# A change to a kernel

A Trainium2 kernel in raw Bass. Each change is traced through the code before it is run; then its result is given, and at the end why.

## The inputs

From the reference program:

~~~python
kernel_name = 'mk_metaformer_d4_conv_nhwc256_r4_f9f41d'
~~~

The reference program's inputs, by name, type and shape:

~~~text
x: float32 [2, 16, 16, 64]
L0_conv_in_proj_w: float32 [64, 256]
L0_conv_conv_w: float32 [128, 128, 3, 3]
L0_conv_conv_b: float32 [128]
L0_conv_xproj_w: float32 [192, 128]
L0_conv_dt_w: float32 [4, 128, 16]
L0_conv_dt_b: float32 [4, 128]
L0_conv_A_logs: float32 [4, 128, 16]
L0_conv_Ds: float32 [4, 128]
L0_conv_out_proj_w: float32 [128, 64]
L0_ffn_Wr: float32 [64, 8]
L0_ffn_br: float32 [8]
L0_ffn_ln_g: float32 [8, 64]
L0_ffn_ln_b: float32 [8, 64]
L0_ffn_W1: float32 [8, 64, 256]
L0_ffn_b1: float32 [8, 256]
L0_ffn_W2: float32 [8, 256, 64]
L0_ffn_b2: float32 [8, 64]
L1_conv_qkv_w: float32 [192, 64]
L1_conv_qkv_b: float32 [192]
L1_conv_proj_w: float32 [64, 64]
L1_conv_proj_b: float32 [64]
L1_conv_rpb: float32 [8, 13, 13]
L1_ffn_Wg: float32 [64, 8]
L1_ffn_bg: float32 [8]
L1_ffn_W1: float32 [8, 64, 256]
L1_ffn_b1: float32 [8, 256]
L1_ffn_W2: float32 [8, 256, 64]
L1_ffn_b2: float32 [8, 64]
L2_conv_W1: float32 [64, 16]
L2_conv_b1: float32 [16]
L2_conv_W2: float32 [16, 36]
L2_conv_b2: float32 [36]
L2_ffn_gate_w: float32 [64, 8]
L2_ffn_gate_b: float32 [8]
L2_ffn_w1: float32 [8, 64, 256]
L2_ffn_b1: float32 [8, 256]
L2_ffn_w2: float32 [8, 256, 64]
L2_ffn_b2: float32 [8, 64]
L3_conv_W: float32 [64, 64]
L3_ffn_gate_w: float32 [64, 16]
L3_ffn_gate_b: float32 [16]
L3_ffn_w1: float32 [16, 64, 128]
L3_ffn_w2: float32 [16, 64, 128]
L3_ffn_w3: float32 [16, 128, 64]
~~~

## The kernel

This version passes the check below. Parts that the changes do not touch are left out, as marked.

~~~python
from contextlib import ExitStack
import concourse.bass as bass
from concourse import mybir
import numpy as np
ALU = mybir.AluOpType
ACT = mybir.ActivationFunctionType
F32 = mybir.dt.float32
BF16 = mybir.dt.bfloat16
X_AXIS = mybir.AxisListType.X
P = 128
BATCH, SIDE, CH = 2, 16, 64
TOKENS = BATCH * SIDE * SIDE
TB = TOKENS // P
HALVES = P // CH
BANK = 512
BIG = 1.0e30
FLT_MAX = 3.4028234663852886e38
INNER, STATE, RANK, DIRS = 128, 16, 16, 4
# ... lines 19 to 25 left out
HC_SLOTS = 4
PAD = SIDE + 2
HEADS, HEAD_CH, WIN = 8, 8, 7
KEY_ROWS = 11
KEYS = KEY_ROWS * SIDE
# ... lines 31 to 37 stand in the diff
E_OF = [8, 8, 8, 16]
LN_OF_FFN = [1, 3, 5, 7]
EPS = [1e-6, 1e-5, 1e-6, 1e-5, 1e-6, 1e-5, 1e-6, 1e-5]
RING = 8
W1_CHUNKS = [(1, 0), (2, 0), (3, 0), (3, 2048)]
# ... lines 43 to 46 left out
def build(nc, d, out):
    ctx = ExitStack()
    with ctx:
        def sb(name, shape, dt=F32):
            return ctx.enter_context(nc.sbuf_tensor(name, shape, dt))
        def sem(name):
            return ctx.enter_context(nc.semaphore(name))
        ps = ctx.enter_context(nc.psum_tensor("ps", [P, 8, BANK], F32))
        def bank(i):
            return ps[:, i, :]
# ... lines 57 to 62 left out
        def k32(name):
            o, n = C32_AT[name]
            return c32[:, o:o + n]
# ... lines 66 to 68 left out
        ident, anti, stack_i = k32("ident"), k32("anti"), k32("stack_i")
        to_scan, anti_to_scan = k32("to_scan"), k32("anti_to_scan")
        state_sum = k32("state_sum").rearrange("p (m c) -> p m c", c=32)
        tap_sum = k32("tap_sum").rearrange("p (r c) -> p r c", c=CH)
        window = k32("window").rearrange("p (q k) -> p q k", k=KEYS)
        ident16, tri16, ones16 = k16("ident"), k16("tri"), k16("ones")
# ... lines 75 to 81 stand in the diff
        def col(name, i=0):
            o = COLS_AT[name][0] + i
            return cols[:, o:o + 1]
        def colv(name):
            o, n = COLS_AT[name]
            return cols[:, o:o + n]
        def row(name):
            o, n = ROWS_AT[name]
            return rows[:, o:o + n]
        x = sb("x", [P, 9, TB, CH])
        xn = sb("xn", [P, TB, HALVES * CH])
        xt = sb("xt", [P, TOKENS])
# ... lines 94 to 100 left out
        aexp = sb("aexp", [P, 64])
        aneg = sb("aneg", [P, 64])
        w_out = sb("w_out", [P, CH])
        idle = sb("idle", [P, 512], BF16)
        log_from, log_at = sb("log_from", [P, 1]), sb("log_at", [P, 1])
# ... lines 106 to 112 stand in the diff
        w_i1 = sb("w_i1", [P, INV_HID])
        w_i2 = sb("w_i2", [P, 5, P])
        w_pt = sb("w_pt", [P, CH])
        arena = sb("arena", [P, ARENA])
        def view(at, n):
            return arena[:, at:at + n]
# ... lines 119 to 135 left out
        z_ = [view(25088, 512)] + [sb(f"z_{k}", [P, 512])[:] for k in range(1, DIRS)]
        z1 = [view(30720, 512)] + [sb(f"z1_{k}", [P, 512])[:] for k in range(1, DIRS)]
        zmax = view(14848, 2048).rearrange("p (k l) -> p k l", k=DIRS)
        zmin = [view(16896, 512)] + [xn.rearrange("p t c -> p (t c)"), xt[:], sb("zmin_3", [P, 512])[:]]
# ... lines 140 to 146 left out
        w1_parts = {1: [view(o, 1024).bitcast(BF16) for o in (11264, 12288)],
                    2: [view(o, 1024).bitcast(BF16) for o in (13312, 14336)],
                    3: [view(o, 2048).bitcast(BF16) for o in (15360, 17408)]}
        stage = view(29320, 2048)
# ... lines 151 to 161 stand in the diff
        ih = view(23176, 512)
        prod = view(23688, 5 * 512).rearrange("p (r l) -> p r l", r=5)
        lg = sb("lg", [P, 64]); dl = sb("dl", [P, 64]); c1 = sb("c1", [P, 64]); oh1 = sb("oh1", [P, 64])
        d2 = sb("d2", [P, 64]); g2 = sb("g2", [P, 64]); c2 = sb("c2", [P, 64]); oh2 = sb("oh2", [P, 64])
        ex = sb("ex", [P, 64]); ww = sb("ww", [P, 64]); wr1 = sb("wr1", [P, 64]); wr2 = sb("wr2", [P, 64])
        m1 = sb("m1", [P, TB]); i1 = sb("i1", [P, TB]); m2 = sb("m2", [P, TB]); i2 = sb("i2", [P, TB])
        th = sb("th", [P, TB]); wa = sb("wa", [P, TB]); wc = sb("wc", [P, TB])
        oh16 = sb("oh16", [P, 32], BF16)
        wp = sb("wp", [P, TB, 48], BF16)
# ... lines 171 to 177 stand in the diff
        xt_padded, w_i2_padded = sem("xt_padded"), sem("w_i2_padded")
        xt_ps, xt_sb, resid = sem("xt_ps"), [sem("xt_sb_act"), sem("xt_sb_dve")], sem("resid")
        zeroed = sem("zeroed")
        zmax_ready, square_ready, log_at_ready = sem("zmax_ready"), sem("square_ready"), sem("log_at_ready")
        half_c1_set = sem("half_c1_set")
        prep_ps, fdt_ps, aexp_ready, aneg_ready = sem("prep_ps"), sem("fdt_ps"), sem("aexp_ready"), sem("aneg_ready")
        fdt_sb, bias_seen, w1_scaled = sem("fdt_sb"), sem("bias_seen"), sem("w1_scaled")
        xi_ps, z_ps, xp_ready, conv_ps, u0_ready = sem("xi_ps"), sem("z_ps"), sem("xp_ready"), sem("conv_ps"), sem("u0_ready")
        zs_ready = sem("zs_ready")
        rev_ps, u_ready, dts_ps, delta_ready = sem("rev_ps"), sem("u_ready"), sem("dts_ps"), sem("delta_ready")
        delta_u_ready, rest_ready = [sem("delta_u_dve"), sem("delta_u_pool")], sem("rest_ready")
        abs_ready, z_ready, log_ready, z1_ready = sem("abs_ready"), sem("z_ready"), sem("log_ready"), sem("z1_ready")
        w_staged, w_rest, w_split = sem("w_staged"), sem("w_rest"), sem("w_split")
        x_rest_ready, x_last_ready, x_twice = sem("x_rest_ready"), sem("x_last_ready"), sem("x_twice")
        zmin_ready, u_back_ready = sem("zmin_ready"), sem("u_back_ready")
        b1f_ready, hc_last = sem("b1f_ready"), sem("hc_last")
        lost_ready, log1p_ready, relu_ready = sem("lost_ready"), [sem("log1p_dve"), sem("log1p_pool")], sem("relu_ready")
        stacked = [sem("stacked0"), sem("stacked1")]
        bc_ps, bc_sb, diag_ready = sem("bc_ps"), sem("bc_sb"), sem("diag_ready")
        dspread, uspread, exp_done = sem("dspread"), sem("uspread"), sem("exp_done")
        mul_done, scan_done, hc_done, sum_done = sem("mul_done"), sem("scan_done"), sem("hc_done"), sem("sum_done")
        gated_ready, proj_ps = sem("gated_ready"), sem("proj_ps")
        logits, gap, gap_act, w_ready, wt_ps, wt_sb = (sem(n) for n in ("logits", "gap", "gap_act", "w_ready", "wt_ps", "wt_sb"))
        hid_ps, hid_ready, y_ready, wb_ps, wb_sb, comb = (sem(n) for n in ("hid_ps", "hid_ready", "y_ready", "wb_ps", "wb_sb", "comb"))
        acc_ready, out_ps, gate_ready = sem("acc_ready"), sem("out_ps"), sem("gate_ready")
        oh_ready, count_ps = sem("oh_ready"), sem("count_ps")
        bias_ready = sem("bias_ready")
        qk_ps, v_ps, q_sb, k_sb, v_sb = (sem(n) for n in ("qk_ps", "v_ps", "q_sb", "k_sb", "v_sb"))
        score, masked, negmax, prob, pt_ps, pt_sb, pv = (sem(n) for n in ("score", "masked", "negmax", "prob", "pt_ps", "pt_sb", "pv"))
        inverse, normed, apr_ps = (sem(n) for n in ("inverse", "normed", "apr_ps"))
        at_sb = [sem("at_sb_dve"), sem("at_sb_act")]
        ih_ps, ih_sb, pad_ready, wq_ps, prod_ready, inv_ps = (sem(n) for n in ("ih_ps", "ih_sb", "pad_ready", "wq_ps", "prod_ready", "inv_ps"))
        stored = sem("stored")
        block = ctx.enter_context(nc.Block())
        def high(v2d):
            return v2d.bitcast(BF16).rearrange("p (l two) -> p l two", two=2)[:, :, 1]
        def tiles(v, n=TB):
            return v.rearrange("p (t e) -> p t e", t=n)
        def spread_last(v, n):
# ... lines 217 to 231 stand in the diff
            return v.rearrange("p (b h w) -> p b h w", b=2, h=SIDE)
        def delta_u(eng, k):
            if k:
                eng.wait_ge(u_ready, 1)
                eng.wait_ge(u_back_ready, 2)
            eng.wait_ge(delta_ready, k + 1)
            eng.tensor_tensor(dd[:, k, 1], dd[:, k, 0], u[:, k], ALU.mult).then_inc(u_made(k)[0], 1)
        def u_made(k):
            return delta_u_ready[k // 2], k % 2 + 1
        def lost(eng, k):
            eng.wait_ge(z1_ready, k + 1)
            eng.tensor_tensor(z1[k], zmax[:, k], z1[k], ALU.subtract).then_inc(lost_ready, 1)
        def log1p(eng, k):
            on = int(k > 0)
            eng.wait_ge(lost_ready, k + 1)
            eng.wait_ge(log_ready, k + 1)
            eng.tensor_tensor(z1[k], z1[k], dd[:, k, 1], ALU.add).then_inc(log1p_ready[on], 1)
        pair_tiles = [[(2 * (i % 2) + s, (i % PAIRS_PER_DIR) // 2) for s in range(2)] for i in range(PAIRS)]
        @block.sync
        def _(sp):
            def get(name, dst, src):
                sp.dma_start(dst, src).then_inc(load[name], 16)
# ... lines 254 to 265 left out
            def stack(k):
                if k == 1:
                    sp.wait_ge(lost_ready, DIRS)
                    sp.wait_ge(log_ready, DIRS)
                if k >= 2:
                    sp.wait_ge(dspread, 2 * PAIRS_PER_DIR * (k - 1))
                    sp.wait_ge(uspread, PAIRS_PER_DIR * (k - 1))
                for part in range(PARTS):
                    if part == 0:
                        sp.wait_ge(*u_made(k))
                    else:
                        sp.wait_ge(rest_ready, 2 * k + part)
                    src = dd[:, k] if part == 0 else res[:, k % 2, part - 1]
                    sp.dma_start(stk[32 * part:32 * part + 32, k % 2], src).then_inc(stacked[k % 2], 16)
# ... lines 280 to 282 left out
            stack(0)
            get("w2_0", w2[0], d["w2_0"])
            get("rpb", bias[:], d["rpb"])
            stack(1)
            get("w_qk", w_qk[:], d["w_qk"])
            get("w_v", w_v[:], d["w_v"])
            get("w_pr", w_pr[:], d["w_pr"])
            stack(2)
# ... lines 291 to 294 left out
            stack(3)
# ... lines 296 to 307 left out
        def _(pool):
# ... lines 309 to 314 left out
            pool.memset(xt[:], 0.0).then_inc(xt_padded, 1)
            pool.memset(xp, 0.0).then_inc(zeroed, 1)
            pool.memset(da.rearrange("p b s (i l) -> p (b s i) l", l=SEQ)[:, :, 0:1], 0.0).then_inc(zeroed, 1)
            pool.memset(log_from[:], LOG_FROM).then_inc(zeroed, 1)
# ... lines 319 to 322 left out
            pool.memset(w1[0:CH, :], 0.0).then_inc(zeroed, 1)
# ... lines 324 to 328 left out
            for i in range(PAIRS - HC_ON_DVE):
# ... lines 330 to 338 left out
                pool.tensor_tensor(hc[:, i % HC_SLOTS], states[i % 4], c_all, ALU.mult).then_inc(hc_done, 1)
# ... lines 340 to 354 left out
            for q in range(2):
                outside = window[:, q].unsqueeze(1).to_broadcast([P, HEADS, KEYS])
                pool.tensor_tensor(bias[:, q], bias[:, q], outside, ALU.add).then_inc(bias_ready, 1)
# ... lines 358 to 360 left out
            pool.memset(view(22528, 2 * PAD * PAD), 0.0).then_inc(zeroed, 1)
            pool.memset(ih, 1.0).then_inc(zeroed, 1)
            pool.wait_ge(zeroed, 6)
            pool.memset(view(26248, 2048)[0:KEY_HALF], 0.0).then_inc(zeroed, 1)
            pool.wait_ge(zeroed, 7)
            for n in range(2, 8):
# ... lines 367 to 371 left out
                if n == 2:
                    for h in range(HEADS):
                        pool.wait_ge(inverse, h + 1)
                        w = pr[:, TB * (h % 4):TB * (h % 4) + TB]
                        pool.tensor_tensor(w, w, spread_last(rrec[:, TB * h:TB * h + TB], KEYS), ALU.mult).then_inc(normed, 1)
        @block.scalar
        def _(act):
            act.wait_ge(xt_padded, 1)
            def turned(n):
                m = P if n % 2 else CH
                act.wait_ge(xt_ps, 2 * n + 1)
                act.activation(xt[0:m, 0:SEQ], turn_bank(n, 0)[0:m, 0:SEQ], ACT.Copy).then_inc(xt_sb[0], 1)
                if n in (3, 5, 7):
                    act.activation(x_last[CH:P, 0:SEQ], turn_bank(n, 0)[CH:P, 0:SEQ], ACT.Copy).then_inc(x_twice, 1)
                    act.wait_ge(xt_sb[1], n + 1)
                    act.activation(x_last[CH:P, SEQ:], turn_bank(n, 1)[CH:P, 0:SEQ], ACT.Copy).then_inc(x_twice, 1)
# ... lines 388 to 393 left out
            act.activation(u[:, 0], bank(3), ACT.Silu, bias=col("conv_b")).then_inc(u0_ready, 1)
            act.preload_act_table_set("natural_log_exp_and_others")
            act.wait_ge(zeroed, 3)
            act.activation(log_at[:], log_from[:], ACT.Ln, bias=1.0).then_inc(log_at_ready, 1)
            def bc_copy(q):
# ... lines 399 to 401 left out
                act.activation(bc[:, q // 2, q % 2], bank(7), ACT.Copy).then_inc(bc_sb, 1)
            def log_of(k):
                act.wait_ge(zmax_ready, k + 1)
                act.activation(dd[:, k, 1], zmax[:, k], ACT.Ln, bias=1.0).then_inc(log_ready, 1)
            def square(k):
                act.wait_ge(zmin_ready, k + 1)
                act.activation(z_[k], zmin[k], ACT.Square, bias=half_c1[:]).then_inc(square_ready, 1)
            for k in range(DIRS):
                act.wait_ge(dts_ps, k + 1)
                act.activation(dd[:, k, 1], bank(k), ACT.Abs, bias=col("dt_b", k)).then_inc(abs_ready, 1)
                act.wait_ge(abs_ready, k + 1)
                act.activation(z_[k], dd[:, k, 1], ACT.Exp, scale=-1.0).then_inc(z_ready, 1)
                act.activation(dd[:, k, 0], bank(k), ACT.Relu, bias=col("dt_b", k)).then_inc(relu_ready, 1)
                if k == 0:
                    log_of(0)
                if k == 1:
# ... lines 418 to 421 left out
                    act.activation(aneg[:], aexp[:], ACT.Copy, scale=-1.0).then_inc(aneg_ready, 1)
            act.wait_ge(rev_ps, 1)
            act.activation(u[:, 1], bank(5), ACT.Copy).then_inc(u_back_ready, 1)
            act.activation(grid(u[:, 3]), columns_first(bank(5)), ACT.Copy).then_inc(u_back_ready, 1)
# ... lines 426 to 429 left out
            for i in range(PAIRS):
                k, ii = divmod(i, PAIRS_PER_DIR)
                if i == 0:
                    act.wait_ge(aneg_ready, 1)
                    act.wait_ge(zeroed, 2)
                if i >= 2:
                    act.wait_ge(scan_done, i - 1)
                for s, (g, m) in enumerate(pair_tiles[i]):
                    act.wait_ge(dspread, 2 * i + s + 1)
                    q = 16 * k + PER_GROUP * g + m
                    act.activation(da[:, i % 2, s].rearrange("p (b l) -> p b l", b=2)[:, :, 1:SEQ],
                                   bank(s).rearrange("p (b l) -> p b l", b=2)[:, :, 1:SEQ],
                                   ACT.Exp, scale=aneg[:, q:q + 1]).then_inc(exp_done, 1)
# ... lines 443 to 446 left out
            def weight_split(c, step):
                f, first = W1_CHUNKS[c]
                act.wait_ge(w_rest, 2 * c + step + 1)
                act.activation(w1_parts[f][step][:, first:first + 2048], high(stage), ACT.Copy).then_inc(w_split, 1)
            def experts(f, func):
                base, base_w = 16 * f, 4 * f
                for j in range(16):
# ... lines 454 to 458 left out
                    b1 = b1f[:, blk:blk + 1] if f == 0 else col(f"b1_{f}", blk)
                    act.activation(hid[:, j % RING], bank(1 + j % 4), func, bias=b1).then_inc(hid_ready, 1)
# ... lines 461 to 467 left out
                    if j == 2 and f < 2:
                        act.wait_ge(gap, f + 1)
                        act.activation(th[:], m2[:], ACT.Tanh, scale=-0.5).then_inc(gap_act, 1)
# ... lines 471 to 473 left out
            def weight_copy(base_w, p):
                act.wait_ge(wb_ps, base_w + p + 1)
                act.activation(wb[:, p], bank(7), ACT.Copy).then_inc(wb_sb, 1)
            act.wait_ge(bias_seen, 1)
            for e in range(8):
                o = w1[CH:P, 2 * e * P:(2 * e + 2) * P]
                last = act.activation(o, o, ACT.Copy, scale=col("ln_g", e)[CH:P])
            last.then_inc(w1_scaled, 1)
            act.preload_act_table(ACT.Gelu)
            turned(1)
            act.wait_ge(b1f_ready, 1)
# ... lines 485 to 495 stand in the diff
                    act.wait_ge(pt_ps, 2 * (h - 4) + 2)
# ... lines 497 to 506 stand in the diff
            experts(1, ACT.Gelu)
            act.preload_act_table(ACT.Exp)
            turned(4)
            act.wait_ge(zeroed, 6)
            act.wait_ge(xt_sb[0], 5)
            act.wait_ge(xt_sb[1], 5)
            act.activation(xpp[0:CH, :, 1:SIDE + 1, 1:SIDE + 1],
                           xt[0:CH].rearrange("p (b h w) -> p b h w", b=2, h=SIDE), ACT.Copy).then_inc(pad_ready, 1)
            act.wait_ge(ih_ps, 1)
            act.activation(ih[0:INV_HID], bank(1)[0:INV_HID], ACT.Identity,
                           bias=col("b_i1")[0:INV_HID]).then_inc(ih_sb, 1)
# ... lines 518 to 525 left out
            for j in range(16):
# ... lines 527 to 530 left out
                if j == 2:
                    act.wait_ge(gap, 4)
                    act.activation(th[:], m2[:], ACT.Tanh, scale=-0.5).then_inc(gap_act, 1)
# ... lines 534 to 538 left out
        def _(pe):
# ... lines 540 to 569 left out
            pe.matmul(bank(1), w_in[:, 0:INNER], xt[:], start=True, stop=True).then_inc(xi_ps, 1)
            pe.matmul(bank(2), w_in[:, INNER:], xt[:], start=True, stop=True).then_inc(z_ps, 1)
# ... lines 572 to 600 left out
            pe.wait_ge(zeroed, 4)
# ... lines 602 to 654 left out
            def experts(f):
# ... lines 656 to 671 left out
                def products(wanted):
                    for part in range(PARTS):
# ... lines 674 to 678 left out
                        for b, blk in wanted:
                            last = pe.matmul(bank(b), w1_parts[f][part // 2][:, blk * P:(blk + 1) * P],
                                             high((xt[:], x_rest, x_last)[part]), start=(part == 0), stop=(part == PARTS - 1),
                                             skip_group_check=True)
                            if part == PARTS - 1 and (f < 3 or blk >= 16):
                                last.then_inc(hid_ps, 1)
                def hidden(p):
# ... lines 686 to 691 left out
                    for q in range(per):
                        j = per * p + q
                        if f < 3:
# ... lines 695 to 699 left out
                            else:
                                pe.matmul(bank(1 + j % 4), w1[:, blk * P:(blk + 1) * P], xt[:], start=True, stop=True)\
# ... lines 702 to 706 left out
                def down(p, between=False):
# ... lines 708 to 711 left out
                    for q in range(per):
# ... lines 713 to 718 left out
                        last = pe.matmul(ps[o:o + CH, 5 + p % 2, :], w2[f][:, blk], hid[:, j % RING],
                                         start=(q < 2), stop=(q >= per - 2), skip_group_check=True)
# ... lines 721 to 752 left out
                for t in range(TB):
                    pe.matmul(bank(0)[:, t * CH:(t + 1) * CH], acc[:, t * P:(t + 1) * P], stack_i,
                              start=(t == 0), stop=False, skip_group_check=True)
                pe.wait_ge(comb, base_w + pairs)
                for t in range(TB):
                    last = pe.matmul(bank(0)[:, t * CH:(t + 1) * CH], tmp[:, (pairs - 1) % 2, t * P:(t + 1) * P], stack_i,
                                     start=False, stop=(t == TB - 1), skip_group_check=True)
                last.then_inc(out_ps, 1)
            experts(0)
# ... lines 762 to 787 stand in the diff
                    if h:
                        pe.wait_ge(pt_sb[g], h)
                    for w in range(2):
                        for kb in range(2):
                            o = (2 * w + kb) * P
# ... lines 793 to 821 stand in the diff
                    last = pe.matmul(bank(1)[:, t * CH:(t + 1) * CH], at[:, a, t * P:(t + 1) * P], w_pr[:, a],
                                     start=(a == 0 and t == 0), stop=(a == 1 and t == TB - 1), skip_group_check=True)
            last.then_inc(apr_ps, 1)
            experts(1)
# ... lines 826 to 828 left out
            pe.matmul(bank(1)[0:INV_HID], w_i1[:], xt[:], start=True, stop=True).then_inc(ih_ps, 1)
# ... lines 830 to 834 left out
            for r in range(5):
                pe.wait_ge(prod_ready, r + 1)
                m = P if r < 4 else CH
                for t in range(TB):
                    last = pe.matmul(bank(7)[:, t * CH:(t + 1) * CH], prod[0:m, r, t * P:(t + 1) * P], tap_sum[0:m, r],
                                     start=(r == 0 and t == 0), stop=(r == 4 and t == TB - 1), skip_group_check=True)
# ... lines 841 to 845 left out
            for t in range(TB):
                last = pe.matmul(bank(1)[:, t * CH:(t + 1) * CH], xt[:, t * P:(t + 1) * P], w_pt[:], start=True, stop=True)
# ... lines 848 to 850 left out
        def _(dve):
# ... lines 852 to 860 left out
            def norm(n):
                src = x[:, n]
# ... lines 863 to 866 left out
                for t in range(TB):
                    mark(dve.bn_stats(stats[:, t], src[:, t]))
# ... lines 869 to 872 left out
                if n == 1:
                    link(dve.tensor_scalar(ve[:, 0], mv[:, :, 1], EPS[n], None, ALU.add))
                    link(dve.reciprocal(sq[:], ve[:, 0]))
                    link(dve.tensor_tensor(sq[:], sq[:], mv[:, :, 1], ALU.mult))
                    dve.tensor_scalar(ve[:, 1], sq[:], EPS[1], None, ALU.add).then_inc(var_ready, 1)
                else:
                    dve.tensor_scalar(ve[:, 0], mv[:, :, 1], EPS[n], None, ALU.add).then_inc(var_ready, 1)
                dve.wait_ge(rstd_ready, n + 1)
                if n == 1:
                    link(dve.tensor_tensor(rstd[:, 1], rstd[:, 0], rstd[:, 1], ALU.mult))
                for t in range(TB):
                    w = 2 if n in (3, 5, 7) else 1
                    last = dve.tensor_scalar(xn[:, t, 0:w * CH].rearrange("p (w c) -> p w c", c=CH),
                                             src[:, t].unsqueeze(1).to_broadcast([P, w, CH]),
                                             mv[:, t, 0:1], rstd[:, 0, t:t + 1], ALU.subtract, ALU.mult)
                    if n == 1:
                        last = dve.tensor_scalar(xn[:, t, CH:P], src[:, t], mv[:, t, 0:1], rstd[:, 1, t:t + 1],
                                                 ALU.subtract, ALU.mult)
# ... lines 891 to 893 left out
                dve.tensor_copy(xt[0:m, SEQ:], turn_bank(n, 1)[0:m, 0:SEQ]).then_inc(xt_sb[1], 1)
            norm(0)
            dve.wait_ge(zeroed, 1)
# ... lines 897 to 912 left out
            def part(k, r):
# ... lines 914 to 919 left out
                src = (dd[:, k] if r == 0 else res[:, k % 2, 0]).rearrange("p v l -> p (v l)")
                dve.tensor_tensor(res[:, k % 2, r].rearrange("p v l -> p (v l)"), src, high(src), ALU.subtract)\
                   .then_inc(rest_ready, 1)
            def bounded(k):
                dve.wait_ge(z_ready, k + 1)
                dve.tensor_scalar(zmax[:, k], z_[k], LOG_FROM, None, ALU.max).then_inc(zmax_ready, 1)
                dve.tensor_scalar(zmin[k], z_[k], LOG_FROM, None, ALU.min).then_inc(zmin_ready, 1)
                dve.wait_ge(zmax_ready, k + 1)
                dve.tensor_scalar(z1[k], zmax[:, k], 1.0, -1.0, ALU.add, ALU.add).then_inc(z1_ready, 1)
# ... lines 929 to 939 left out
            def delta(k):
# ... lines 941 to 945 left out
                dve.scalar_tensor_tensor(out=dd[:, k, 0], in0=z_[k], scalar=LOG_C2, in1=z1[k],
                                         op0=ALU.mult, op1=ALU.add).then_inc(delta_ready, 1)
# ... lines 948 to 957 left out
            dve.tensor_tensor(b1f[:], bank(4)[:, 0:16], colv("b1_0"), ALU.add).then_inc(b1f_ready, 1)
            def times_b(i):
# ... lines 960 to 965 left out
                dve.tensor_tensor(states[i % 4], ps[:, 2 + 2 * (i % 2):4 + 2 * (i % 2), :], b_all, ALU.mult).then_inc(mul_done, 1)
            times_b(0)
            for i in range(PAIRS):
# ... lines 969 to 974 left out
                dve.tensor_tensor_scan(h,
                                       da[:, i % 2].rearrange("p s l -> p (s l)"),
                                       h,
                                       0.0, ALU.mult, ALU.add).then_inc(scan_done, 1)
# ... lines 979 to 992 left out
            for i in range(PAIRS - HC_ON_DVE, PAIRS):
                dve.wait_ge(scan_done, i + 1)
                dve.wait_ge(sum_done, (i - HC_SLOTS) // 2 + 1)
                dve.tensor_tensor(hc[:, i % HC_SLOTS], states[i % 4], c_all, ALU.mult).then_inc(hc_last, 1)
            dve.wait_ge(sum_done, PAIRS // 2)
            dve.wait_ge(zs_ready, 1)
            dve.tensor_tensor(gated, bank(6), zs, ALU.mult).then_inc(gated_ready, 1)
            def add(n, src, sem_, count):
# ... lines 1001 to 1004 left out
            def split_input(f):
                dve.wait_ge(xt_sb[0], LN_OF_FFN[f] + 1)
                dve.wait_ge(xt_sb[1], LN_OF_FFN[f] + 1)
                dve.tensor_tensor(x_rest, xt[:], high(xt[:]), ALU.subtract).then_inc(x_rest_ready, 1)
# ... lines 1009 to 1014 left out
            def router(f):
# ... lines 1016 to 1019 left out
                link(dve.tensor_tensor(lg[:, 0:n], bank(7)[:, 0:n], row(f"br_{f}"), ALU.add))
                link(dve.tensor_reduce(m1[:], tiles(lg[:, 0:n]), X_AXIS, ALU.max))
                link(dve.tensor_tensor(tiles(dl[:, 0:n]), tiles(lg[:, 0:n]), spread_last(m1[:], e_n), ALU.subtract))
                link(dve.scalar_tensor_tensor(out=c1[:, 0:n], in0=dl[:, 0:n], scalar=0.0, in1=rank_of[e_n],
                                              op0=ALU.is_ge, op1=ALU.mult))
# ... lines 1025 to 1030 left out
                if f == 2:
                    dve.sem_inc(gap, 1)
                    dve.wait_ge(gap_act, 3)
                    link(dve.tensor_reduce(m2[:], tiles(ex[:, 0:n]), X_AXIS, ALU.add))
                    link(dve.reciprocal(i2[:], m2[:]))
                    dve.wait_ge(count_ps, 1)
                    link(dve.scalar_tensor_tensor(out=c2[:, 0:n], in0=bank(0)[:, 0:n], scalar=float(CAPACITY), in1=oh1[:, 0:n],
                                                  op0=ALU.is_le, op1=ALU.mult))
                    link(dve.tensor_tensor(tiles(ww[:, 0:n]), tiles(c2[:, 0:n]), spread_last(i2[:], e_n), ALU.mult))
                else:
                    link(dve.scalar_tensor_tensor(out=d2[:, 0:n], in0=oh1[:, 0:n], scalar=-BIG, in1=dl[:, 0:n],
                                                  op0=ALU.mult, op1=ALU.add))
# ... lines 1043 to 1045 left out
                    link(dve.tensor_tensor(c2[:, 0:n], g2[:, 0:n], rank_of[e_n], ALU.mult))
# ... lines 1047 to 1050 left out
                    mark(dve.tensor_scalar(wa[:], th[:], 0.5, 0.5, ALU.mult, ALU.add))
                    link(dve.tensor_scalar(wc[:], th[:], -0.5, 0.5, ALU.mult, ALU.add))
                    mark(dve.tensor_tensor(tiles(wr1[:, 0:n]), tiles(oh1[:, 0:n]), spread_last(wa[:], e_n), ALU.mult))
                    link(dve.tensor_tensor(tiles(wr2[:, 0:n]), tiles(oh2[:, 0:n]), spread_last(wc[:], e_n), ALU.mult))
                    link(dve.tensor_tensor(ww[:, 0:n], wr1[:, 0:n], wr2[:, 0:n], ALU.add))
# ... lines 1056 to 1063 left out
            def combine(f, p):
# ... lines 1065 to 1068 left out
                b2 = col(f"b2_{f}", p) if f < 3 else 0.0
                dve.scalar_tensor_tensor(out=o, in0=bank(5 + p % 2), scalar=b2, in1=wb[:, p],
                                         op0=ALU.add, op1=ALU.mult).then_inc(comb, 1)
                if 0 < p < pairs - 1:
                    dve.wait_ge(comb, base_w + p + 1)
                    last = dve.tensor_tensor(acc, acc, tmp[:, p % 2], ALU.add)
# ... lines 1075 to 1078 left out
            def finish(f):
                n = LN_OF_FFN[f]
                if f < 2 or f == 3:
                    add(n, bank(0)[:, 0:TB * CH], out_ps, f + 1)
# ... lines 1083 to 1085 left out
                mark(dve.tensor_scalar(nan_a, y, FLT_MAX, 1.0e4, ALU.is_gt, ALU.mult))
                mark(dve.tensor_scalar(nan_b, y, -FLT_MAX, -1.0e4, ALU.is_lt, ALU.mult))
                link(dve.tensor_scalar(finite, y, 0.0, 0.0, ALU.mult, ALU.is_equal))
                link(dve.tensor_tensor(nan_a, nan_a, nan_b, ALU.add))
                link(dve.copy_predicated(nan_a, finite, y))
                dve.tensor_tensor(x[:, n + 1], x[:, n], nan_a.rearrange("p (t c) -> p t c", t=TB), ALU.add).then_inc(resid, 1)
            norm(1)
            router(0)
            for p in range(4):
# ... lines 1095 to 1110 stand in the diff
            dve.wait_ge(bias_ready, 2)
            def inverse_sums(h):
                dve.wait_ge(prob, TB * h + TB)
                dve.reciprocal(rrec[:, TB * h:TB * h + TB], rsum[:, TB * h:TB * h + TB]).then_inc(inverse, 1)
# ... lines 1115 to 1121 stand in the diff
                    dve.tensor_tensor_reduce(sm[:, unit % 16], bank(1 + (unit // 2) % 4)[:, o:o + KEYS], bias[:, t % 2, h],
                                             1.0, -3.0e38, ALU.add, ALU.max, mx[:, unit:unit + 1]).then_inc(masked, 1)
                dve.wait_ge(masked, TB * h + TB)
                dve.tensor_scalar(nmx[:, TB * h:TB * h + TB], mx[:, TB * h:TB * h + TB], -1.0, None, ALU.mult)\
# ... lines 1126 to 1135 stand in the diff
            dve.wait_ge(apr_ps, 1)
            settle()
            dve.tensor_tensor(x[:, 3], xb, bank(1)[:, 0:256].rearrange("p (t c) -> p t c", t=TB), ALU.add).then_inc(resid, 1)
            norm(3)
# ... lines 1140 to 1147 left out
            dve.wait_ge(zeroed, 6)
            dve.tensor_copy(xpp[CH:P, :, 1:SIDE + 1, 0:SIDE],
                            xt[0:CH].rearrange("p (b h w) -> p b h w", b=2, h=SIDE)).then_inc(pad_ready, 1)
            dve.wait_ge(pad_ready, 2)
            for r, taps in enumerate(TAP_BLOCKS):
                dve.wait_ge(wq_ps, r + 1)
                whole = len(taps) == 2 and taps[1] == taps[0] + 1
                for half, tap in enumerate(taps[:1] if whole else taps):
                    dy, dx = divmod(tap, 3)
                    rows_ = slice(0, P) if whole else slice(CH * half, CH * half + CH)
                    dx -= half
                    last = dve.tensor_tensor(grid(prod[rows_, r]), grid(bank(2 + r)[rows_]),
                                             xpp[rows_, :, dy:dy + SIDE, dx:dx + SIDE], ALU.mult)
                last.then_inc(prod_ready, 1)
            add(4, bank(7)[:, 0:256], inv_ps, 1)
# ... lines 1163 to 1169 left out
            add(6, bank(1)[:, 0:256], proj_ps, 2)
            norm(7)
            split_input(3)
            def gate_mul(j):
# ... lines 1174 to 1176 left out
                dve.tensor_tensor(hid[:, j % RING], gate[:, j % 2], bank(gate_bank(j) + 1), ALU.mult).then_inc(hid_ready, 1)
# ... lines 1178 to 1184 left out
def _places(sizes):
    at, o = {}, 0
    for n, s in sizes:
        at[n] = (o, s)
# ... lines 1189 to 1199 stand in the diff
         "w_qk", "w_v", "w_pr", "w_i1", "w_i2", "w_pt"] + [f"{a}_{f}" for a in ("w1", "w2", "wr") for f in range(4)]
ARENA = 27136 + (HC_SLOTS + 2) * 1024
def scan_order():
    i = np.arange(INNER)
    return GROUPS * (i % 32) + i // 32
def tap_rows():
    rows = np.full((5, P), -1)
    for r, taps in enumerate(TAP_BLOCKS):
        for half, tap in enumerate(taps):
            rows[r, CH * half:CH * half + CH] = tap * CH + np.arange(CH)
    return rows
def constants():
    c = {n: np.zeros((P, s), np.float32) for n, (_, s) in C32_AT.items()}
    i = np.arange(P)
    c["ident"][:] = np.eye(P)
    c["anti"][:] = np.eye(P)[::-1]
    c["to_scan"][scan_order(), i] = 1
    c["anti_to_scan"][P - 1 - scan_order(), i] = 1
    c["stack_i"][:] = np.tile(np.eye(CH), (2, 1))
# ... lines 1219 to 1221 left out
    for r in range(5):
        ok = rows[r] >= 0
        c["tap_sum"][i[ok], r * CH + rows[r][ok] // TAPS] = 1
    start = np.clip(np.arange(SIDE) - WIN // 2, 0, SIDE - WIN)
    for q in range(2):
        qi, qj = 8 * q + i // SIDE, i % SIDE
        key = np.arange(KEYS)
        ki, kj = KEY_ROW0[q] + key // SIDE, key % SIDE
# ... lines 1230 to 1237 stand in the diff
    h["ident"][:] = np.eye(P)
    h["tri"][:] = np.triu(np.ones((P, P)))
    h["ones"][:] = 1
    for m in range(PER_GROUP):
# ... lines 1242 to 1251 left out
    return np.concatenate(list(c.values()), 1), np.concatenate(list(h.values()), 1).astype(mybir.dt.np(BF16))
def lay_out(a):
    def rows_to(w, n=P):
        return np.concatenate([w, np.zeros((n - w.shape[0], *w.shape[1:]), w.dtype)], 0)
# ... lines 1256 to 1259 left out
    o["w_in"] = rows_to(np.concatenate([w_in[:, :INNER], w_in[:, INNER:][:, scan_order()]], 1))
# ... lines 1261 to 1263 left out
    o["w_xdt"] = np.stack([xproj[half * (k // 2) + RANK * (k % 2):][:RANK] for k in range(DIRS)], 1)
    o["w_dt"] = a["L0_conv_dt_w"].transpose(2, 0, 1)
    o["w_bc"] = np.stack([np.stack([np.tile(xproj[half * (k // 2) + 2 * RANK + 2 * STATE * v + STATE * (k % 2):][:STATE].T, (1, TILE_CH))
# ... lines 1267 to 1273 left out
    o["w1_3"] = np.concatenate([a["L3_ffn_" + n].transpose(1, 0, 2).reshape(CH, -1) for n in ("w1", "w2")], 1)
    o["w2_3"] = a["L3_ffn_w3"].transpose(1, 0, 2)
    for f, n in enumerate(("L0_ffn_Wr", "L1_ffn_Wg", "L2_ffn_gate_w", "L3_ffn_gate_w")):
        o[f"wr_{f}"] = rows_to(a[n])
    i, key = np.arange(P)[:, None], np.arange(KEYS)
    o["rpb"] = np.zeros((P, 2, HEADS, KEYS), np.float32)
    for q in range(2):
        di = KEY_ROW0[q] + key // SIDE - (8 * q + i // SIDE) + WIN - 1
        dj = key % SIDE - i % SIDE + WIN - 1
        di, dj = np.broadcast_arrays(di, dj)
        near = (di >= 0) & (di < 2 * WIN - 1) & (dj >= 0) & (dj < 2 * WIN - 1)
# ... lines 1285 to 1291 stand in the diff
        o["w_pr"][32 * (h % 4):32 * (h % 4) + HEAD_CH, h // 4] = a["L1_conv_proj_w"].T[HEAD_CH * h:HEAD_CH * (h + 1)]
    o["w_i1"] = rows_to(a["L2_conv_W1"])
    w_i2 = np.concatenate([a["L2_conv_W2"], a["L2_conv_b2"][None]], 0)
    rows = tap_rows()
    of = np.where(rows < 0, 0, rows // (TAPS * CH // INV_GROUPS) * TAPS + rows % TAPS)
    o["w_i2"] = w_i2[:, of]
    o["w_pt"] = rows_to(a["L3_conv_W"])
    c = {n: np.zeros((P, s), np.float32) for n, (_, s) in COLS_AT.items()}
    c["conv_b"][:, 0] = a["L0_conv_conv_b"]
    c["dt_b"][:] = a["L0_conv_dt_b"].T
    c["ds"][:] = a["L0_conv_Ds"].T
    c["ds"][:, 1::2] = c["ds"][::-1, 1::2]
# ... lines 1304 to 1310 stand in the diff
    o["cols"] = np.concatenate(list(c.values()), 1)
    r = [np.tile(a[n], TB) for n in ("L0_ffn_br", "L1_ffn_bg", "L2_ffn_gate_b", "L3_ffn_gate_b")]
    o["rows"] = np.concatenate([*r, qkv_b[2 * CH:], a["L1_conv_proj_b"]])
    return {n: np.ascontiguousarray(v) for n, v in o.items()}
def kernel(**inputs):
    import concourse.bacc as bacc
    from concourse.bass_utils import run_bass_kernel_spmd
    arrays = lay_out({n: np.asarray(v) for n, v in inputs.items()})
# ... lines 1319 to 1325 left out
~~~

## The check

Each version is built for the chip and then run in the instruction-level simulator with its race detector on. The run must end, and the outputs must be finite and agree with the reference within bounds. A version can fail by a data race, a semaphore race, a deadlock, NaN or inf, wrong values, a read of memory that it has not written, or a refusal by the build. The simulator fills memory that was never written with NaN and refuses most reads of bytes that still belong to an earlier tile.

## Change 1, to the kernel above

~~~diff
--- before.py
+++ after.py
@@ -31,7 +31,6 @@
 KEY_HALF = KEYS // 2
 KEY_ROW0 = [0, 5]
 UNITS = TB * HEADS
-AHEAD = 3
 TAPS, INV_GROUPS, INV_HID = 9, 4, 16
 TAP_BLOCKS = [(0, 1), (4, 5), (6, 7), (3, 2), (8,)]
 CAPACITY = 80
@@ -75,7 +74,6 @@
         spread = k16("spread").rearrange("p (m c) -> p m c", c=P)
         spread_w = {8: k16("spread_w8").rearrange("p (m c) -> p m c", c=P),
                     16: k16("spread_w16").rearrange("p (m c) -> p m c", c=P)}
-        head_mask = k32("head_mask")
         rank_of = {8: k32("rank8"), 16: k32("rank16")}
         cols = sb("cols", [P, COLS_N])
         rows = sb("rows", [P, ROWS_N])
@@ -106,7 +104,7 @@
         half_c1 = sb("half_c1", [P, 1])
         wr = [sb(f"wr_{f}", [P, E_OF[f]]) for f in range(4)]
         b1f = sb("b1f", [P, 16])
-        w_qk = sb("w_qk", [P, 2, P])
+        w_qk = sb("w_qk", [P, 4, P])
         w_v = sb("w_v", [P, CH])
         w_pr = sb("w_pr", [P, 2, CH])
         bias = sb("bias", [P, 2, HEADS, KEYS])
@@ -151,11 +149,11 @@
         x_rest = view(31368, 512)
         x_last = view(31880, 512)
         w2 = [sb("w2_0", [P, 16, CH])[:]] + [view(19456 + 1024 * f, 1024).rearrange("p (b c) -> p b c", c=CH) for f in range(3)]
-        qf, kf = view(0, 512), view(512, 512)
-        qz = view(1024, 4096).rearrange("p (h l) -> p h l", h=HEADS)
+        qf = view(0, 1024).rearrange("p (a l) -> p a l", a=2)
+        kf = view(1024, 1024).rearrange("p (a l) -> p a l", a=2)
         sm = view(5120, 16 * KEYS).rearrange("p (r k) -> p r k", r=16)
         pr = view(7936, 16 * KEYS).rearrange("p (r k) -> p r k", r=16)
-        pt = view(23688, 4 * 512)[0:KEY_HALF].rearrange("p (r l) -> p r l", r=4)
+        pt = [view(o, 1024)[0:KEY_HALF].rearrange("p (g l) -> p g l", g=2) for o in (2048, 3072, 4096, 23688)]
         vz = view(26248, 2048)[0:KEY_HALF].rearrange("p (u h c) -> p u h c", u=8, h=HEADS)
         at = view(28296, 1024).rearrange("p (a l) -> p a l", a=2)
         xpp = view(22528, 2 * PAD * PAD).rearrange("p (b h w) -> p b h w", b=2, h=PAD)
@@ -171,7 +169,7 @@
         wt = view(10752, 256).bitcast(BF16)[0:48]
         nan_a = view(11008, 256)
         nan_b, finite = view(23688, 256), view(23944, 256).bitcast(mybir.dt.uint32)
-        mx = sb("mx", [P, UNITS]); nmx = sb("nmx", [P, UNITS]); rsum = sb("rsum", [P, UNITS]); rrec = sb("rrec", [P, UNITS])
+        mx, nmx, rsum, rrec = (z_[1][:, UNITS * n:UNITS * n + UNITS] for n in range(4))
         load = {n: sem("l_" + n) for n in LOADS}
         dve_step, pool_step = sem("dve_step"), sem("pool_step")
         var_ready, rstd_ready, ln_ready = sem("var_ready"), sem("rstd_ready"), sem("ln_ready")
@@ -217,15 +215,14 @@
             return v.unsqueeze(2).to_broadcast([v.shape[0], v.shape[1], n])
         def probs_copy(eng, h, g):
             eng.wait_ge(pt_ps, 2 * h + g + 1)
-            if h >= 2:
-                eng.wait_ge(pv, h - 1)
-            src, dst = bank(5 + g)[0:KEY_HALF], pt[:, 2 * (h % 2) + g]
+            if h >= 4:
+                eng.wait_ge(pv, (h - 4) // 2 + 1)
+            src, dst = bank(5 + g)[0:KEY_HALF], pt[h % 4][:, g]
             if g == 0:
                 eng.activation(dst, src, ACT.Copy).then_inc(pt_sb[0], 1)
             else:
                 eng.tensor_copy(dst, src).then_inc(pt_sb[1], 1)
         pt_sb = [sem("pt_sb_act"), sem("pt_sb_dve")]
-        qz_ready = [sem("qz_ready_dve"), sem("qz_ready_act")]
         def columns_first(v):
             return v.rearrange("p (b h w) -> p b w h", b=2, h=SIDE)
         def grid(v):
@@ -485,11 +482,9 @@
             experts(0, ACT.Gelu)
             act.preload_act_table(ACT.Exp)
             turned(2)
-            act.wait_ge(qk_ps, 1)
-            act.activation(qf, bank(1), ACT.Identity, bias=col("q_b")).then_inc(q_sb, 1)
-            act.wait_ge(q_sb, 1)
-            for h in range(1, HEADS, 2):
-                act.activation(qz[:, h], qf, ACT.Copy, scale=head_mask[:, h:h + 1]).then_inc(qz_ready[1], 1)
+            for a in range(2):
+                act.wait_ge(qk_ps, (2, 4)[a])
+                act.activation(kf[:, a], bank((7, 0)[a]), ACT.Identity, bias=col("k_b", a)).then_inc(k_sb, 1)
             for h in range(HEADS):
                 act.wait_ge(negmax, h + 1)
                 if h >= 4:
@@ -497,10 +492,11 @@
                 for unit in range(TB * h, TB * h + TB):
                     act.activation(pr[:, unit % 16], sm[:, unit % 16], ACT.Exp, bias=nmx[:, unit:unit + 1],
                                    accum_out=rsum[:, unit:unit + 1]).then_inc(prob, 1)
-                if h >= 1:
-                    probs_copy(act, h - 1, 0)
+                if h >= 2:
+                    probs_copy(act, h - 2, 0)
+            probs_copy(act, HEADS - 2, 0)
             probs_copy(act, HEADS - 1, 0)
-            act.wait_ge(pv, 8)
+            act.wait_ge(pv, 4)
             act.activation(at[:, 1], bank(7), ACT.Copy).then_inc(at_sb[1], 1)
             act.preload_act_table(ACT.Gelu)
             turned(3)
@@ -762,26 +758,30 @@
             got("w_qk", "w_v", "w_pr")
             turn(2)
             turned(2)
-            for a in range(2):
-                pe.matmul(bank(1 + a), w_qk[:, a], xt[:], start=True, stop=True).then_inc(qk_ps, 1)
+            pe.matmul(bank(0), w_qk[:, 0], xt[:], start=True, stop=True).then_inc(qk_ps, 1)
+            pe.matmul(bank(7), w_qk[:, 2], xt[:], start=True, stop=True).then_inc(qk_ps, 1)
+            pe.matmul(bank(6), w_qk[:, 1], xt[:], start=True, stop=True).then_inc(qk_ps, 1)
             for t in range(TB):
                 for kb in range(2):
                     k0 = (t // 2) * SEQ + KEY_ROW0[t % 2] * SIDE + kb * KEY_HALF
                     last = pe.matmul(bank(5)[0:KEY_HALF, (2 * t + kb) * CH:(2 * t + kb + 1) * CH],
                                      xt[:, k0:k0 + KEY_HALF], w_v[:], start=True, stop=True)
             last.then_inc(v_ps, 1)
-            def scores(h):
-                pe.wait_ge(qz_ready[h % 2], h // 2 + 1)
-                if h >= 2:
-                    pe.wait_ge(masked, TB * (h - 2) + TB)
+            def head_rows(h):
+                return slice(32 * (h % 4), 32 * (h % 4) + HEAD_CH), h // 4
+            def scores(m):
                 for t in range(TB):
-                    unit = TB * h + t
+                    if m and t % 2 == 0:
+                        pe.wait_ge(masked, 2 * TB * (m - 1) + TB + t + 2)
                     k0 = (t // 2) * SEQ + KEY_ROW0[t % 2] * SIDE
-                    o = 256 * (unit % 2)
-                    last = pe.matmul(bank(1 + (unit // 2) % 4)[:, o:o + KEYS], qz[:, h, t * P:(t + 1) * P],
-                                     kf[:, k0:k0 + KEYS], start=True, stop=True)
-                    if t % 2:
-                        last.then_inc(score, 1)
+                    for h in (2 * m, 2 * m + 1):
+                        unit = TB * h + t
+                        o = 256 * (unit % 2)
+                        r, a = head_rows(h)
+                        last = pe.matmul(bank(1 + (unit // 2) % 4)[:, o:o + KEYS], qf[r, a, t * P:(t + 1) * P],
+                                         kf[r, a, k0:k0 + KEYS], start=True, stop=True)
+                        if t % 2:
+                            last.then_inc(score, 1)
             def probs_turn(h):
                 pe.wait_ge(normed, h + 1)
                 for g in range(2):
@@ -793,29 +793,35 @@
                             last = pe.transpose(bank(5 + g)[0:KEY_HALF, o:o + P],
                                                 pr[:, (TB * h + 2 * g + w) % 16, kb * KEY_HALF:(kb + 1) * KEY_HALF], ident)
                     last.then_inc(pt_ps, 1)
-            def values(h):
-                o = 32 * (h % 4)
+            def values(m):
                 for g in range(2):
-                    pe.wait_ge(pt_sb[g], h + 1)
+                    pe.wait_ge(pt_sb[g], 2 * m + 2)
                     for w in range(2):
                         t = 2 * g + w
                         for kb in range(2):
-                            last = pe.matmul(ps[o:o + 32, 7 * (h // 4), t * P:(t + 1) * P],
-                                             vz[:, 2 * t + kb, h], pt[:, 2 * (h % 2) + g, (2 * w + kb) * P:(2 * w + kb + 1) * P],
-                                             start=(kb == 0), stop=(kb == 1))
+                            for h in (2 * m, 2 * m + 1):
+                                o = 32 * (h % 4)
+                                last = pe.matmul(ps[o:o + 32, 7 * (h // 4), t * P:(t + 1) * P],
+                                                 vz[:, 2 * t + kb, h], pt[h % 4][:, g, (2 * w + kb) * P:(2 * w + kb + 1) * P],
+                                                 start=(kb == 0), stop=(kb == 1), skip_group_check=True)
                 last.then_inc(pv, 1)
             pe.wait_ge(q_sb, 1)
             pe.wait_ge(k_sb, 1)
-            for h in range(AHEAD):
-                scores(h)
+            scores(0)
+            pe.matmul(bank(0), w_qk[:, 3], xt[:], start=True, stop=True).then_inc(qk_ps, 1)
+            scores(1)
             pe.wait_ge(v_sb, 1)
-            for h in range(HEADS):
-                if h + AHEAD < HEADS:
-                    scores(h + AHEAD)
-                probs_turn(h)
-                if h:
-                    values(h - 1)
-            values(HEADS - 1)
+            pe.wait_ge(q_sb, 2)
+            pe.wait_ge(k_sb, 2)
+            for m in range(HEADS // 2):
+                if m:
+                    if m + 1 < HEADS // 2:
+                        scores(m + 1)
+                probs_turn(2 * m)
+                probs_turn(2 * m + 1)
+                if m:
+                    values(m - 1)
+            values(HEADS // 2 - 1)
             for a in range(2):
                 pe.wait_ge(at_sb[a], 1)
                 for t in range(TB):
@@ -1095,16 +1101,17 @@
                 combine(0, p)
             finish(0)
             norm(2)
-            dve.wait_ge(qk_ps, 2)
-            dve.tensor_scalar(kf, bank(2), col("k_b"), None, ALU.add).then_inc(k_sb, 1)
-            dve.wait_ge(q_sb, 1)
-            for h in range(0, HEADS, 2):
-                dve.tensor_scalar(qz[:, h], qf, head_mask[:, h:h + 1], None, ALU.mult).then_inc(qz_ready[0], 1)
-            dve.wait_ge(v_ps, 1)
-            v_b = row("v_b")[0:KEY_HALF].unsqueeze(1).to_broadcast([KEY_HALF, 8, CH])
-            dve.wait_ge(zeroed, 7)
-            dve.tensor_tensor(vz[:, :, :, 0:HEAD_CH], bank(5)[0:KEY_HALF].rearrange("p (u h c) -> p u h c", u=8, h=HEADS),
-                              v_b.rearrange("p u (h c) -> p u h c", h=HEADS), ALU.add).then_inc(v_sb, 1)
+            def queries(a):
+                dve.wait_ge(qk_ps, (1, 3)[a])
+                dve.tensor_scalar(qf[:, a], bank((0, 6)[a]), col("q_b", a), float(HEAD_CH) ** -0.5, ALU.add, ALU.mult)\
+                   .then_inc(q_sb, 1)
+            def values_biased():
+                dve.wait_ge(v_ps, 1)
+                v_b = row("v_b")[0:KEY_HALF].unsqueeze(1).to_broadcast([KEY_HALF, 8, CH])
+                dve.wait_ge(zeroed, 7)
+                dve.tensor_tensor(vz[:, :, :, 0:HEAD_CH], bank(5)[0:KEY_HALF].rearrange("p (u h c) -> p u h c", u=8, h=HEADS),
+                                  v_b.rearrange("p u (h c) -> p u h c", h=HEADS), ALU.add).then_inc(v_sb, 1)
+            queries(0)
             pr_b = row("pr_b").unsqueeze(1).to_broadcast([P, TB, CH])
             xb = nan_a.rearrange("p (t c) -> p t c", t=TB)
             mark(dve.tensor_tensor(xb, x[:, 2], pr_b, ALU.add))
@@ -1115,7 +1122,7 @@
             for h in range(HEADS):
                 for t in range(TB):
                     unit = TB * h + t
-                    dve.wait_ge(score, unit // 2 + 1)
+                    dve.wait_ge(score, 4 * (h // 2) + 2 * (t // 2) + h % 2 + 1)
                     if unit >= 16:
                         dve.wait_ge(prob, unit - 15)
                     o = 256 * (unit % 2)
@@ -1126,10 +1133,13 @@
                    .then_inc(negmax, 1)
                 if h >= 1:
                     inverse_sums(h - 1)
+                if h == 0:
+                    values_biased()
+                    queries(1)
                 if h >= 2:
                     probs_copy(dve, h - 2, 1)
             inverse_sums(HEADS - 1)
-            dve.wait_ge(pv, 4)
+            dve.wait_ge(pv, 2)
             dve.tensor_copy(at[:, 0], bank(0)).then_inc(at_sb[0], 1)
             probs_copy(dve, HEADS - 2, 1)
             probs_copy(dve, HEADS - 1, 1)
@@ -1189,11 +1199,11 @@
         o += s
     return at, o
 C32_AT, C32_COLS = _places([("ident", P), ("anti", P), ("to_scan", P), ("anti_to_scan", P), ("stack_i", CH), ("state_sum", PER_GROUP * 32),
-                            ("tap_sum", 5 * CH), ("window", 2 * KEYS), ("head_mask", HEADS), ("rank8", TB * 8), ("rank16", TB * 16)])
+                            ("tap_sum", 5 * CH), ("window", 2 * KEYS), ("rank8", TB * 8), ("rank16", TB * 16)])
 C16_AT, C16_COLS = _places([("ident", P), ("tri", P), ("ones", P), ("spread", PER_GROUP * P),
                             ("spread_w8", 4 * P), ("spread_w16", 8 * P)])
 COLS_AT, COLS_N = _places([("conv_b", 1), ("dt_b", 4), ("ds", 4), ("b1_0", 16), ("b1_1", 16), ("b1_2", 16),
-                           ("b2_0", 4), ("b2_1", 4), ("b2_2", 4), ("q_b", 1), ("k_b", 1), ("b_i1", 1),
+                           ("b2_0", 4), ("b2_1", 4), ("b2_2", 4), ("q_b", 2), ("k_b", 2), ("b_i1", 1),
                            ("ln_g", 8), ("ln_b", 8)])
 ROWS_AT, ROWS_N = _places([("br_0", 32), ("br_1", 32), ("br_2", 32), ("br_3", 64), ("v_b", CH), ("pr_b", CH)])
 LOADS = ["x", "c32", "c16", "cols", "rows", "w_in", "alog", "w_xdt", "w_dt", "w_conv", "w_bc", "w_out", "rpb",
@@ -1230,8 +1240,6 @@
         inside = ((ki[None] >= start[qi][:, None]) & (ki[None] < start[qi][:, None] + WIN)
                   & (kj[None] >= start[qj][:, None]) & (kj[None] < start[qj][:, None] + WIN))
         c["window"][:, q * KEYS:(q + 1) * KEYS] = np.where(inside, 0.0, -BIG)
-    for h in range(HEADS):
-        c["head_mask"][HEAD_CH * h:HEAD_CH * (h + 1), h] = float(HEAD_CH) ** -0.5
     c["rank8"][:] = np.tile(8 - np.arange(8), TB)
     c["rank16"][:] = np.tile(16 - np.arange(16), TB)
     h = {n: np.zeros((P, s), np.float32) for n, (_, s) in C16_AT.items()}
@@ -1285,7 +1293,13 @@
         token, at = np.nonzero(near)
         o["rpb"][token, q, :, at] = a["L1_conv_rpb"][:, di[near], dj[near]].T
     qkv, qkv_b = a["L1_conv_qkv_w"], a["L1_conv_qkv_b"]
-    o["w_qk"] = rows_to(np.stack([np.tile(qkv[CH * w:CH * (w + 1)].T, (1, 2)) for w in range(2)], 1))
+    o["w_qk"] = np.zeros((P, 4, P), np.float32)
+    head_bias = np.zeros((4, P), np.float32)
+    for w in range(2):
+        for h in range(HEADS):
+            at, of = slice(32 * (h % 4), 32 * (h % 4) + HEAD_CH), slice(CH * w + HEAD_CH * h, CH * w + HEAD_CH * (h + 1))
+            o["w_qk"][:CH, 2 * w + h // 4, at] = qkv[of].T
+            head_bias[2 * w + h // 4, at] = qkv_b[of]
     o["w_v"] = rows_to(qkv[2 * CH:].T)
     o["w_pr"] = np.zeros((P, 2, CH), np.float32)
     for h in range(HEADS):
@@ -1304,7 +1318,7 @@
     for f, n in enumerate(("L0_ffn_b1", "L1_ffn_b1", "L2_ffn_b1")):
         c[f"b1_{f}"][:] = a[n].reshape(16, P).T
         c[f"b2_{f}"][:] = a[n[:-1] + "2"].reshape(4, P).T
-    c["q_b"][:, 0], c["k_b"][:, 0] = np.tile(qkv_b[0:CH], 2), np.tile(qkv_b[CH:2 * CH], 2)
+    c["q_b"][:], c["k_b"][:] = head_bias[0:2].T, head_bias[2:4].T
     c["b_i1"][:INV_HID, 0] = a["L2_conv_b1"]
     c["ln_g"][CH:] = a["L0_ffn_ln_g"].T
     c["ln_b"][CH:] = a["L0_ffn_ln_b"].T
~~~

### Trace

1. Hunks in order.
 - `AHEAD` and `head_mask` are removed.
 - `w_qk` grows from [P,2,P] to [P,4,P].
 - `qf`, `kf` become two halves of 512 each at arena 0 and 1024. `qz` goes. `pt` becomes four [88,2,512] views at 2048, 3072, 4096 and 23688.
 - `mx, nmx, rsum, rrec` become 32-column slices of `z_[1]`.
 - `probs_copy` uses ring `h % 4` and a new `pv` wait. `qz_ready` goes.
 - ACT: K biasing from banks 7 and 0, copies lag by two heads, final `pv` is 4.
 - PE: four QK matmuls in banks 0, 7, 6, 0; `scores(m)` and `values(m)` work per head pair.
 - DVE: `queries(a)`, `values_biased`, new `score` index, `pv` 2.
 - Host: column tables, `w_qk`, `q_b`/`k_b` packing.

2. Arena addresses. `qf` 0–1024, `kf` 1024–2048, `pt[0..2]` 2048–5120, `sm` 5120–7936, `pr` 7936–10752, `pt[3]` 23688–24712, `vz` 26248–28296, `at` 28296–29320. Nothing overlaps; the old `qf`/`kf`/`qz` covered the same 0–5120 and the old `pt` ran to 25736. Do new writers meet old readers? The first write to `qf` follows `qk_ps`, which follows `turned(2)`, `norm(2)` and `finish(0)`, hence `out_ps`, so the printed experts(0) matmuls are behind it. The other views in this range are left out.

3. `z_[1]` as statistics. It is the separate tensor `z_1` of 512 columns; 4×32 = 128 fit. Its printed readers are `delta(1)` on DVE and the Exp/Square chain of layer 0, all finished before layer 1. First access per column: `mx` is written by `tensor_tensor_reduce`, `nmx` after `masked`, `rsum` by `accum_out`, `rrec` after `prob`. Each is written before it is read. Other uses of `z_1`, if any, are left out.

4. Host packing. For w=0, h=5: `at` is 32..40, `of` is 40..48, index 0+1. `qkv[of].T` is [64,8], matching `o["w_qk"][:CH, 1, 32:40]`. For K, indices are 2 and 3. `c["q_b"][:]` is [P,2] and `head_bias[0:2].T` is [128,2]. Unused columns have zero weight and bias, so unused rows of `qf`, `kf` are finite zero. The scale 8^-0.5 moves from `head_mask` into `queries` as add then multiply, which gives the same value. `w_pr` already uses rows 32(h%4)..+8, as does the output of `values`.

5. QK banks and counts. Issue order is Q0 bank 0, K0 bank 7, Q1 bank 6, then K1 bank 0: `qk_ps` 1, 2, 3, 4. DVE waits (1,3) on banks (0,6); ACT waits (2,4) on banks (7,0). They match. Could K1 overwrite bank 0 before DVE has read Q0? PE passes `pe.wait_ge(q_sb, 1)` before `scores(0)`, so no. Could `values(0)` overwrite K1 in bank 0? `pe.wait_ge(k_sb, 2)` stands before the m loop. Bank 6 before `probs_turn(0)`: `q_sb` 2. Bank 5: `v_sb` 1. Bank 7 before `values(2)`: `k_sb` 1. K1 reads `xt`, next overwritten in turned(3) after the attention. Closed.

6. Scores and row tiles. Operands are `qf[r, a, ...]` [8,128] and `kf[r, a, ...]` [8,176] on matching partitions 0/32/64/96, starts the Trainium skill's TensorE page admits. The skill's PSUM page warns that two row tiles must not write one PSUM bank at once. Is that met? Heads 0,1 at t=0,1: units 0,1 go to bank 1 and units 4,5 to bank 3; at t=2,3 banks 2 and 4. Neighbouring matmuls of different row tiles use different banks. Heads 2,3 return to banks 1 and 3 only after `masked` 8·0+4+0+2 = 6, i.e. units 0–5 have been read, and to banks 2 and 4 after 8. For m=3, t=2 the wait is 16+4+4 = 24, all of heads 0–5. The DVE reads of those banks order the earlier writes. Closed.

7. Score counts. Per pair: t=1 gives h even, h odd; t=3 again. DVE wait for h=0: 1, 3; h=1: 2, 4; h=7: 12+1+1 = 14 and 16. Each equals the increment of the wanted matmul; the skill states that matmuls complete in program order. Closed.

8. `values`. PSUM output `ps[o:o+32, ...]`, heads 2m and 2m+1 interleaved with kb. Does the second head's `start` clear the first's bits? Heads 0 and 1 occupy quadrants 0–31 and 32–63 of bank 0. The skill's PSUM page clears bits per bank and quadrant, so the open groups are independent. For one head, kb=0 and kb=1 of one t finish before the next t starts. Different column tiles in one bank are allowed. `vz` has 32 columns per head, zeroed, so all 128 rows are written before `at` is copied.

9. `pt` reuse. Copy of head 4 into `pt[0]` waits `pv` 1, which covers heads 0,1; head 5 also 1; heads 6,7 wait 2. `values(m)` waits `pt_sb[g]` 2m+2. `at[:,0]` needs heads 0–3, `pv` 2; `at[:,1]` needs `pv` 4, and four increments exist.

10. Deadlock trace, start. DVE `queries(0)`, ACT `kf` 0, PE `scores(0)`, K1; ACT `kf` 1. DVE masks h=0, sends `negmax`, then `values_biased` and `queries(1)`, whose PE producers were issued before `scores(0)`. DVE masks h=1, `masked` 8, so `scores(1)` runs. DVE h=2: `inverse_sums(1)` precedes `probs_copy(0,1)`, which needs only `normed` 1. `probs_turn(1)` needs `normed` 2 and `pt_sb` 1 of both engines; ACT gives its copy after the h=2 exponentials, for which `negmax` 3 is already out.

11. Middle and last. At m=1, `scores(2)` needs `masked` 16 after DVE h=3, which needs only `probs_turn(0)` at h=2. DVE h=4 waits `pt_ps` 6: `probs_turn(2)` needs `normed` 3 (inverse at h=3) and `pt_sb` 2 (copies of head 1 at h=3). `probs_turn(3)` needs `inverse_sums(3)` at h=4, before that wait. At m=2, `scores(3)` needs `masked` 24 after DVE h=5, whose `probs_copy(3,1)` needs `probs_turn(3)`, earlier on PE. DVE h=6 copies head 4 with `pv` 1, issued at m=1. DVE's `pv` 2 comes from `values(1)`, needing copies of heads 2,3 only, after turns 4 and 5, whose `pt_sb` 5 are given at h=6. ACT copies heads 6,7 after the loop with `pt_ps` 13, 15; turn 7 needs the head 6 copies, in order. No cycle.

12. `pr` ring. ACT at h=4 writes slots 0–3 after `pt_ps` 2, turn 0 finished; the scaling by Pool precedes that. `sm` reuse keeps `prob` unit−15. Closed.

13. Operand legality. `queries` mixes a pointer and an immediate with one PSUM input; ACT Identity with pointer bias reads PSUM; both are legal. SBUF grows by 1024 B for `w_qk`, minus 512 B and 32 B, plus 8 B (488 B net); the total cannot be formed. No printed user of `AHEAD`, `qz` or `head_mask` remains.

14. Weighing. No fault was found. The riskiest access is the second use of bank 0 (Q0, K1, then head outputs), closed by `pe.wait_ge(q_sb, 1)` and `pe.wait_ge(k_sb, 2)`; next are the row-tiled scores, closed by separate banks and the `masked` wait. What remains is unseen aliasing, SBUF space and how the builder takes 8-row operands at partition 96. Forecast: it passes.

Verdict before the run: it passes the check (chance of passing: 85 in 100).

### Result

The version passed the check. It also gave the right result on a Trainium2 chip.

## Why change 1 passed

A near version failed with a data race:

~~~text
PsumBankConflict: PSUM bank conflict (core 0): DVE READ(ps) and the earlier PE WRITE(ps) both use PSUM bank 2, partitions 0-31, and nothing orders them: the earlier instruction is PE instruction #391 and engine DVE is only synchronized with PE instructions through #388.
Prior Instruction I-1522 :  PE Matmult out=[dt.float32@ps_set+1280:[[4096, 128], [1, 176]]] in=[dt.float32@arena_set+1360:[[33280, 8], [1, 176]], dt.float32@arena_set+384:[[33280, 8], [1, 128]]] start_tensor_calc=True stop_tensor_calc=True tile_size=(32, 128) tile_position=(0, 0)  update:S[score]++1
[cut]
~~~

From that version to this one:

~~~diff
--- before.py
+++ after.py
@@ -1123,5 +1123,5 @@
                 for t in range(TB):
                     unit = TB * h + t
-                    dve.wait_ge(score, unit // 2 + 1)
+                    dve.wait_ge(score, 4 * (h // 2) + 2 * (t // 2) + h % 2 + 1)
                     if unit >= 16:
                         dve.wait_ge(prob, unit - 15)
~~~

The easiest place to break was the match between the order in which PE raises `score` and the value DVE waits for. `scores(m)` walks t outside and the heads 2m, 2m+1 inside, incrementing after odd t. For m=0 the counts are 1 (head 0, t=1), 2 (head 1, t=1), 3 (head 0, t=3), 4 (head 1, t=3). `dve.wait_ge(score, 4 * (h // 2) + 2 * (t // 2) + h % 2 + 1)` asks 3 for head 0 at t=2 and t=3.

The near version kept `unit // 2 + 1`, which asks 2 for units 2 and 3. That was right while one head's four tiles were issued together. The message's matmul writes `ps` at 1280 = 2·512 + 256, from `kf` at 1360 − 1024 = 336 and `qf` at 384: head 0, t=3, unit 3, bank 2. Count 2 belongs to head 1, t=1, matching "only synchronized with PE instructions through #388"; two t=2 matmuls then put head 0, t=3 at #391. The DVE instruction is cut; likely it is the read of unit 2 or 3.

The rule, from the message and the Trainium skill's PSUM page: two engines on one bank and quadrant need an ordering wait. Matmuls completing in order, from the skill's TensorE page, makes the new count sufficient.

The trace in hindsight. The forecast was right. Step 7 decided it: its values 1, 3, then 2, 4, and 14 and 16 recount correctly; in the same places the near version asks 1, 2, then 3, 4, and 15 and 16. Step 6 covers the reverse direction, with `masked` 6, 8 and 24 correct.

Step 3 is false in "Its printed readers are `delta(1)` on DVE and the Exp/Square chain": the printed Exp and Square write `z_[k]`, and `bounded(k)` also reads it, through both `tensor_scalar` lines taking `z_[k]`. These are layer 0 uses.

Steps 2 and 3 leave some aliasing to left-out lines, and step 13 leaves the SBUF total open; the pass settles the space and the 8-row operands for the builder, and the chip run gave the right result.

To carry over. When a producer loop is reordered from head-major to tile-major within head pairs, recompute every consumer's semaphore count from the new issue order, checking that it covers the last write to the PSUM bank being read.
